# A change to a kernel

A Trainium2 kernel in raw Bass. Each change is traced through the code before it is run; then its result is given, and at the end why.

## The inputs

From the reference program:

~~~python
kernel_name = 'mk_perceiver_d4_seqx_r8_5e0c7f'
~~~

The reference program's inputs, by name, type and shape:

~~~text
x: float32 [128, 32, 128]
ctx_2048: float32 [128, 257, 256]
mask_BxS2_if0: int32 [128, 257]
L0_xattn_W_in: float32 [128, 128]
L0_xattn_b_in: float32 [128]
L0_xattn_g_res: float32 [128]
L0_xattn_g_init: float32 [256]
L0_attn_Wq: float32 [128, 128]
L0_attn_Wk: float32 [128, 32]
L0_attn_Wv: float32 [128, 32]
L0_attn_Wo: float32 [128, 128]
L0_ffn_w_q: float32 [128, 2048]
L0_ffn_bn_gamma: float32 [2048]
L0_ffn_bn_beta: float32 [2048]
L0_ffn_keys: float32 [8, 32, 2, 128]
L0_ffn_down_embed: float32 [1024, 128]
L0_ffn_up_embed: float32 [1024, 128]
L1_xattn_w_qkv: float32 [384, 128]
L1_xattn_w_proj: float32 [128, 128]
L1_xattn_b_proj: float32 [128]
L1_attn_W_in: float32 [128, 512]
L1_attn_conv_w: float32 [256, 1, 4]
L1_attn_W_x: float32 [256, 32]
L1_attn_W_dt: float32 [16, 256]
L1_attn_b_dt: float32 [256]
L1_attn_W_Bp: float32 [16, 256]
L1_attn_D_param: float32 [256]
L1_attn_W_out: float32 [256, 128]
L1_ffn_W_fc: float32 [512, 128]
L1_ffn_ln_w: float32 [512]
L1_ffn_ln_b: float32 [512]
L1_ffn_W_proj: float32 [128, 512]
L2_xattn_Wq: float32 [128, 1024]
L2_xattn_Wkv: float32 [256, 2048]
L2_xattn_null_kv: float32 [2, 64]
L2_xattn_Wout: float32 [1024, 128]
L2_xattn_ln_scale: float32 [128]
L2_xattn_ln_bias: float32 [128]
L2_attn_Wq: float32 [128, 128]
L2_attn_bq: float32 [128]
L2_attn_Wk: float32 [128, 128]
L2_attn_bk: float32 [128]
L2_attn_Wv: float32 [128, 128]
L2_attn_bv: float32 [128]
L2_attn_temperature: float32 [16, 1, 1]
L2_ffn_w1: float32 [512, 128]
L2_ffn_b1: float32 [512]
L2_ffn_w2: float32 [128, 512]
L2_ffn_b2: float32 [128]
L3_xattn_W_in: float32 [128, 128]
L3_xattn_b_in: float32 [128]
L3_xattn_g_res: float32 [128]
L3_xattn_g_init: float32 [256]
L3_attn_Wf: float32 [128, 1, 1]
L3_attn_Wi: float32 [128, 1, 1]
L3_attn_Wh: float32 [128, 1, 1]
L3_ffn_W_lin: float32 [128, 128]
L3_ffn_b_lin: float32 [128]
L3_ffn_gate_w: float32 [8, 128]
L3_ffn_left: float32 [8, 128, 4]
L3_ffn_right: float32 [8, 4, 128]
~~~

## The kernel

This version passes the check below. Parts that the changes do not touch are left out, as marked.

~~~python
from contextlib import ExitStack
import concourse.bass as bass
import numpy as np
from concourse import mybir
F32 = mybir.dt.float32
BF16 = mybir.dt.bfloat16
I32 = mybir.dt.int32
U32 = mybir.dt.uint32
ALU = mybir.AluOpType
ACT = mybir.ActivationFunctionType
X = mybir.AxisListType.X
XY = mybir.AxisListType.XY
ds = bass.ds
B, SEQ, D = 128, 32, 128
CTX, CD = 257, 256
P = 128
BT = P // SEQ
TILES = B * SEQ // P
HEADS = 16
# ... lines 20 to 50 left out
class Core:
    def __init__(self, nc, dram, ctx):
        self.nc, self.dram, self.sems = nc, dram, []
# ... lines 54 to 58 left out
        self.eps = ctx.enter_context(nc.sbuf_tensor("eps", [P, 1], F32))
        self.half = ctx.enter_context(nc.sbuf_tensor("minus_half", [P, 1], F32))
        self.psum = ctx.enter_context(nc.psum_tensor("psum", [P, 8, 512], F32))
    def c(self, name):
        return self.const[:, CONST_AT[name]:CONST_AT[name] + CONST_WIDTHS[name]]
    def sem(self, name):
        handle = self.nc.alloc_semaphore(name=name)
        self.sems.append(handle)
        return handle
# ... lines 68 to 71 left out
class Front:
    def __init__(self, core, stage, name, S, bank, transposed=True, rms=False, pack=1, xn=None):
        nc = core.nc
        self.core, self.nc, self.S, self.bank, self.rms, self.pack = core, nc, S, bank, rms, pack
        sb = lambda n, w: stage.enter_context(nc.sbuf_tensor(f"{name}_front_{n}_sb", [P, S, w], F32))
# ... lines 77 to 79 left out
            self.xnT = sb("xnT", P)
        self.moments, self.rstd_done, self.normed, self.turned, self.xnT_done = (
            core.sem(f"{name}_front_{n}") for n in ("moments", "rstd_done", "normed", "turned", "xnT_done"))
# ... lines 83 to 86 left out
    def dve_moments(self, dve, n, only=None):
# ... lines 88 to 93 left out
    def pool_rstd(self, pool, n, only=None):
# ... lines 95 to 99 left out
        eps, half = spread_s(self.core.eps), spread_s(self.core.half)
# ... lines 101 to 108 left out
        self.nc.gpsimd.tensor_tensor(self.rstd[:, lo:hi, :], column(0), half, ALU.pow).then_inc(self.rstd_done, count)
    def dve_normalise(self, dve, n, only=None):
# ... lines 111 to 114 left out
    def pe_transpose(self, pe, n, only=None):
# ... lines 116 to 119 left out
    def act_copy(self, act, n, only=None):
# ... lines 121 to 125 left out
def load(eng, items, sem):
    for dst, src in items:
        eng.dma_start(dst, src).then_inc(sem, 16)
    return 16 * len(items)
# ... lines 130 to 144 left out
def start(core):
    nc, dram = core.nc, core.dram
    LOADS = 4
    with ExitStack() as st:
        sb = lambda n, shape, dt=F32: st.enter_context(nc.sbuf_tensor(f"start_{n}", shape, dt))
# ... lines 150 to 164 left out
        const_in, x_in, lens_in, plug_out, plug_in = (
            core.sem(n) for n in ("const_in", "x_in", "lens_in", "plug_out", "plug_in"))
        plug_done, pos_done, pick_done, scanned, mat_done = (
            core.sem(n) for n in ("plug_done", "pos_done", "pick_done", "scanned", "mat_done"))
        ctx_in = [core.sem(f"ctx_in{q}") for q in range(LOADS)]
        squared, summed_part, summed, rs_done = (core.sem(n) for n in (
# ... lines 171 to 174 left out
        def _(sp):
# ... lines 176 to 182 left out
            sp.dma_start(plug_all[:, :], flat.to_broadcast([P, B * SEQ])).then_inc(plug_in, 16)
# ... lines 184 to 215 left out
        def _(dve):
# ... lines 217 to 242 left out
            nc.vector.tensor_scalar(ms[:, 1, :], ms[:, 0, :], 1.0 / CD, LN_EPS, ALU.mult, ALU.add).then_inc(summed, 1)
# ... lines 244 to 261 left out
def depool_cross(core, name):
    nc, dram = core.nc, core.dram
    S = 4
    GROUPS = TILES // S
    with ExitStack() as st:
        sb = lambda n, shape, dt=F32: st.enter_context(nc.sbuf_tensor(f"{name}_{n}", shape, dt))
# ... lines 268 to 272 left out
        xnT = sb("xnT", [D, 3, S, P])
# ... lines 274 to 277 left out
        w_in, rows_in, w_done, xnT_done, patch_done, centred, out_done, added = (core.sem(f"{name}_{n}") for n in (
# ... lines 279 to 284 left out
        def _(sp):
            load(sp, [(g_init[:, :], dram[f"{name}_g_init"][:, 0:D].to_broadcast([P, D])),
                      (b_in[:, :], dram[f"{name}_b_in"].to_broadcast([P, D]))], rows_in)
            load(sp, [(w[:, :], dram[f"{name}_W_in_T"]), (g_res[:, :], dram[f"{name}_g_res"])], w_in)
# ... lines 289 to 312 left out
        def _(act):
# ... lines 314 to 319 left out
            for g in range(GROUPS):
# ... lines 321 to 325 left out
                nc.scalar.copy(xnT[:, g % 3, :, :], turn_bank(g)).then_inc(xnT_done, 1)
# ... lines 327 to 350 left out
        def _(pe):
# ... lines 352 to 358 left out
            def out(g):
                pe.wait_ge(patch_done, g + 1)
                if g >= 2:
                    pe.wait_ge(added, g - 1)
                pe.wait_ge(xnT_done, g + 1)
                for s in range(S):
                    nc.tensor.matmul(out_bank(g)[:, s, :], core.depool[:, g * S + s, :], patch[:, g * S + s, :], start=True,
                                     stop=False)
                    last = nc.tensor.matmul(out_bank(g)[:, s, :], xnT[:, g % 3, s, :], w[:, :], start=False, stop=True)
                last.then_inc(out_done, 1)
# ... lines 369 to 379 left out
def rotary_attention(core, name):
    nc, dram = core.nc, core.dram
    W = 4
    with ExitStack() as st:
        sb = lambda n, shape, dt=F32: st.enter_context(nc.sbuf_tensor(f"{name}_{n}", shape, dt))
# ... lines 385 to 400 left out
        (w_in, zeroed, projected, v_done, roped, masked, scored, shifted, exped, summed, normal, turned, probT_done,
         mixed, mixT_done, out_done, added) = (core.sem(f"{name}_{n}") for n in (
# ... lines 403 to 406 left out
        def _(sp):
            load(sp, [(w_qk[:, :, :], dram[f"{name}_Wqk"]), (w_o[:, :, :], dram[f"{name}_Wo"])], w_in)
            sp.wait_ge(zeroed, 1)
            load(sp, [(w_v[:, g, 8 * g:8 * g + 8], dram[f"{name}_Wv"][:, 8 * g:8 * g + 8]) for g in range(G)], w_in)
# ... lines 411 to 432 left out
        def _(act):
# ... lines 434 to 436 left out
            def exp(t, s):
                act.wait_ge(shifted, t + 1)
                nc.scalar.activation(prob[:, s, :, :], prob[:, s, :, :], ACT.Exp).then_inc(exped, 1)
# ... lines 440 to 446 left out
            def step(t, j, live):
                if live(0):
                    front.act_copy(act, t - j, only=j)
                if live(3):
# ... lines 451 to 460 stand in the diff
            rope = core.c("rope").rearrange("p (f w) -> p f w", f=4)
            band = core.c("band").rearrange("p (a w) -> p a w", a=1).to_broadcast([P, HEADS, SEQ])
            def add_band(t, s):
# ... lines 464 to 507 left out
        def _(pe):
            def project(t, s):
                pe.wait_ge(front.xnT_done, t + 1)
                for f in range(4):
                    nc.tensor.matmul(bank_b(s)[:, f * P:(f + 1) * P], w_qk[:, f, :], front.xnT[:, s, :], start=True, stop=True)
                for b in range(BT):
                    for g in range(G):
                        last = nc.tensor.matmul(bank_a(s)[32 * g:32 * g + 32, b * 32:(b + 1) * 32],
                                                front.xnT[:, s, b * 32:(b + 1) * 32], w_v[:, g, :], start=True, stop=True)
# ... lines 517 to 536 left out
            def out(t, s):
                pe.wait_ge(mixT_done, t + 1)
                for h in range(G):
                    last = nc.tensor.matmul(bank_a(s)[:, 0:D], mixT[:, s, h, :], w_o[:, h, :], start=(h == 0), stop=(h == G - 1))
                last.then_inc(out_done, 1)
            def step(t, j, live):
# ... lines 543 to 545 left out
                    front.pe_transpose(pe, t - j, only=j)
                if live(3):
                    turn(t - 3, (j - 3) % W)
                if live(0):
# ... lines 550 to 558 stand in the diff
    nc, dram = core.nc, core.dram
    H, K, TOP, KG = 8, 32, 8, 16
    E = K * K
    with ExitStack() as outer:
        keep = lambda n, shape, dt=F32: outer.enter_context(nc.sbuf_tensor(f"{name}_{n}", shape, dt))
# ... lines 564 to 567 left out
        experts_in = core.sem(f"{name}_experts_in")
        query_keys(core, name, w_sim, b_sim, down, up, experts_in)
        S, RING = 2, 4
        sb = keep
# ... lines 572 to 588 left out
        HALVES, HALF = 2, E // 2
        raw_prob = lambda k: core.psum[:, 4 + k, :]
        half = lambda t, k: t[:, k * HALF:(k + 1) * HALF]
        shifted_mean = sb("shifted_mean", [P, S])
        front = Front(core, outer, f"{name}2", S, lambda s: core.psum[:, 7, 0:P])
        (centred, simmed, sims_ready, topped, paired, valued, squared, cubed, tanhed, gelued, bested, cut, exped, inverted, shared, biased, summed, probs, used, kept,
         mixed, out_done) = (core.sem(f"{name}_{n}") for n in (
             "centred", "simmed", "sims_ready", "topped", "paired", "valued", "squared", "cubed", "tanhed", "gelued", "bested", "cut", "exped", "inverted", "shared", "biased", "summed", "probs", "used",
             "kept", "mixed", "out_done"))
        block = outer.enter_context(nc.Block())
# ... lines 599 to 643 left out
        def _(act):
# ... lines 645 to 658 left out
            def phase(t, s, before, after):
                for h in range(H):
# ... lines 661 to 663 left out
                    for k in range(HALVES):
                        act.wait_ge(kept, (t * H + h - 1 + RING) * HALVES + k + 1)
                        nc.scalar.activation(raw_prob(k), half(sums[:, h % RING, :, :].rearrange("p i j -> p (i j)"), k),
# ... lines 667 to 690 left out
        def _(dve):
# ... lines 692 to 723 left out
            def phase(t, s, before, after):
                o = 1 - s
                for h in range(H):
# ... lines 727 to 729 left out
                    for k in range(HALVES):
                        dve.wait_ge(probs, (t * H + h) * HALVES + k + 1)
                        nc.vector.scalar_tensor_tensor(
                            half(prob[:, h % RING, :], k), half(sums[:, h % RING, :, :].rearrange("p i j -> p (i j)"), k),
# ... lines 734 to 767 left out
        def _(pe):
            def sim(t, s):
                pe.wait_ge(front.xnT_done, t + 1)
                nc.tensor.matmul(SIMS, front.xnT[:, s, :], w_sim[:, :], start=True, stop=True).then_inc(simmed, 1)
# ... lines 772 to 811 left out
def query_keys(core, name, w_sim, b_sim, down, up, experts_in):
    nc, dram = core.nc, core.dram
    CHUNK, KG, K = 8, 16, 32
    TOKENS = B * SEQ
    with ExitStack() as st:
        sb = lambda n, shape, dt=F32: st.enter_context(nc.sbuf_tensor(f"{name}_keys_{n}", shape, dt))
# ... lines 818 to 837 left out
        (wq_in, filled, gram_done, mean_done, row_made, row_done, outer_made, cov_done, cov_w, cov_w_done,
         stats_made, var_done, rstd_q, keys_done, keys_b_done, sim_made, b_made) = (core.sem(f"{name}_{n}") for n in names)
# ... lines 840 to 923 left out
def context_attention(core, name):
    nc, dram = core.nc, core.dram
    KEYS = CTX + SEQ
    scale = 8 ** -0.5
    with ExitStack() as outer:
        keep = lambda n, shape, dt=F32: outer.enter_context(nc.sbuf_tensor(f"{name}_{n}", shape, dt))
# ... lines 930 to 932 left out
        v_rows = nc.dram_tensor(f"{name}_v_rows", (B, SEQ, D), F32).ap()
        w_proj = keep("w_proj", [D, D])
        b_proj = keep("b_proj", [1, D])
        w_in, v_sent = core.sem(f"{name}_w_in"), core.sem(f"{name}_v_sent")
# ... lines 937 to 957 left out
        k_in = [core.sem(f"{name}_k_in{b}") for b in range(BT)]
        v_in = [core.sem(f"{name}_v_in{b}") for b in range(BT)]
        ends_in = [core.sem(f"{name}_ends_in{pair}") for pair in range(BT // 2)]
        (zeroed, prepared, scored, maxed, exped, ended, inverted, spread_out, turned0, turned1, turned_tail, copied0, copied1,
         end_copied, mixed, joined, out_done) = (core.sem(f"{name}_{n}") for n in (
             "zeroed", "prepared", "scored", "maxed", "exped", "ended", "inverted", "spread_out", "turned0", "turned1", "turned_tail",
             "copied0", "copied1", "end_copied", "mixed", "joined", "out_done"))
        block = outer.enter_context(nc.Block())
# ... lines 966 to 1007 left out
        def _(pool):
            def prepare(t, b):
                pool.wait_ge(scored, t * BT + b - BT + 1 + BT)
                cols = slice(b * SEQ, (b + 1) * SEQ)
# ... lines 1012 to 1014 left out
            def spread_inverse(t, b):
                pool.wait_ge(inverted, t * BT + b + 1)
                pool.wait_ge(mixed, t * BT + b - 1 + 2)
                nc.gpsimd.tensor_tensor(
                    inv_bd[:, b % 2, :, :, :],
                    inv[:, b % 2, :].rearrange("p (g h d) -> p g h d", h=1, d=1).to_broadcast([P, G, G, 8]),
                    core.c("group").rearrange("p (g h d) -> p g h d", g=1, d=1).to_broadcast([P, G, G, 8]),
                    ALU.mult).then_inc(spread_out, 1)
            def copy_end(t, b):
                ones = core.ones[:, 0:KEYS - 2 * P].rearrange("p (g w) -> p g w", g=1).to_broadcast([P, G, KEYS - 2 * P])
                pool.wait_ge(exped, t * BT + b + 1)
                nc.gpsimd.tensor_tensor(end[:, b % 2, :, 0:KEYS - 2 * P], prob[:, b % 2, :, 2 * P:KEYS], ones,
                                        ALU.mult).then_inc(ended, 1)
# ... lines 1028 to 1036 stand in the diff
            prepare(0, 1)
            over_tiles(pool, tile)
        @block.scalar
        def _(act):
# ... lines 1041 to 1095 left out
        def _(pe):
            def score(t, b):
                pe.wait_ge(k_in[b], (t + 1) * 16)
                pe.wait_ge(prepared, t * BT + b + 1)
                for g in range(G):
                    rows = slice(32 * g, 32 * g + 32)
                    ins = nc.tensor.matmul(scores(g), q_bd[rows, b % 2, :, :].rearrange("p j w -> p (j w)"),
                                           k_all[rows, b, :], start=True, stop=True)
# ... lines 1104 to 1163 left out
def own_qkv(core, name, qT, kT, v, v_rows, v_sent, scale, w_in, w_proj, b_proj):
    nc, dram = core.nc, core.dram
    S, U = 8, 2
    with ExitStack() as st:
        w = st.enter_context(nc.sbuf_tensor(f"{name}_w", [D, 3 * D], F32))
        front = Front(core, st, name, S, lambda s: core.psum[:, s // 4, s % 4 * P:s % 4 * P + P], pack=4)
        made, q_done, kv_done = (core.sem(f"{name}_own_{n}") for n in ("made", "q_done", "kv_done"))
        block = st.enter_context(nc.Block())
        @block.sync
        def _(sp):
            load(sp, [(w[:, :], dram[f"{name}_w_qkv_T"]), (w_proj[:, :], dram[f"{name}_w_proj_T"]),
# ... lines 1175 to 1202 left out
        def _(pe):
            pe.wait_ge(w_in, 48)
            pe.sem_inc(q_done, U)
            with pe.Fori(0, TILES // S) as it:
                front.pe_transpose(pe, it * S)
                for u in range(U):
                    xnT = front.xnT[:, 4 * u:4 * u + 4, :].rearrange("p s w -> p (s w)")
                    pe.wait_ge(front.xnT_done, it * S + 4 * u + 4)
                    pe.wait_ge(q_done, it * U + u + 1)
                    nc.tensor.matmul(core.psum[:, 2 + u, :], w[:, 0:D], xnT, start=True, stop=True)
# ... lines 1213 to 1217 left out
def gated_scan(core, name):
    nc, dram = core.nc, core.dram
    W, C, N, R = 4, 2, 512, 16
# ... lines 1221 to 1223 left out
    with ExitStack() as st:
        sb = lambda n, shape, dt=F32: st.enter_context(nc.sbuf_tensor(f"{name}_{n}", shape, dt))
# ... lines 1226 to 1240 left out
        xnT = sb("xnT", [D, 2, N])
# ... lines 1242 to 1244 left out
        (cleared, wts_in, scaled, u_made, u_done, z_made, z_done, low_made, low_done, dt_made, b_made, soft_in, soft_done,
         ub_done, y_done, out_done, added) = (core.sem(f"{name}_{n}") for n in (
# ... lines 1247 to 1274 left out
        def _(act):
            def turn_copy(t):
                act.wait_ge(front.turned, (t + 1) * W)
                nc.scalar.copy(xnT[:, t % 2, :], x_bank).then_inc(front.xnT_done, 1)
# ... lines 1279 to 1294 left out
            def gates(t):
                if t >= 3:
                    act.wait_ge(y_done, t - 2)
                for c in range(C):
                    act.wait_ge(u_made, t * C + c + 1)
# ... lines 1300 to 1359 left out
        def _(pe):
# ... lines 1361 to 1372 left out
            def convolve(t):
# ... lines 1374 to 1376 left out
                for c in range(C):
# ... lines 1378 to 1381 left out
                    last.then_inc(u_made, 1)
            def gate(t):
                for c in range(C):
                    nc.tensor.matmul(z_bank(c), w_in[:, C + c, :], xnT[:, t % 2, :], start=True, stop=True).then_inc(z_made, 1)
            def widen(t):
# ... lines 1387 to 1392 left out
                for c in range(C):
                    rows = slice(32 * c, 32 * c + 32)
                    nc.tensor.matmul(dt_bank(c), w_low[rows, :], low[rows, t % 2, :], start=True, stop=True).then_inc(dt_made, 1)
                for c in range(C):
                    rows = slice(64 + 32 * c, 96 + 32 * c)
                    nc.tensor.matmul(u_bank(c), w_low[rows, :], low[rows, t % 2, :], start=True, stop=True).then_inc(b_made, 1)
# ... lines 1399 to 1426 left out
def ternary_ffn(core, name):
    nc, dram = core.nc, core.dram
    W, FIRST, H = 4, 8, 512
    C = H // P
    with ExitStack() as st:
        sb = lambda n, shape, dt=F32: st.enter_context(nc.sbuf_tensor(f"{name}_{n}", shape, dt))
# ... lines 1433 to 1442 left out
        xnT = sb("xnT", [D, W, P])
# ... lines 1444 to 1453 left out
        (fc_in, proj_in, ln_in, masses, summed, fc_done, proj_done, scaled, mean_done, centred, bias_made, bias_done, xnT_done, wide,
         gelued, h_moments, h_rstd_done, turned, hT_done, out_done, biased, added) = (core.sem(f"{name}_{n}") for n in (
# ... lines 1456 to 1459 left out
        live = lambda t: 0 <= t < TILES
        @block.sync
        def _(sp):
            load(sp, [(w_fc[:, :], dram[f"{name}_W_fc_T"])], fc_in)
            load(sp, [(w_proj[:, :, :], dram[f"{name}_W_proj_T"])], proj_in)
            load(sp, [(ln_w[:, :], dram[f"{name}_ln_w"]), (ln_b[:, :], dram[f"{name}_ln_b"])], ln_in)
        @block.gpsimd
        def _(pool):
            front.pool_rstd(pool, 0, only=range(0, FIRST))
            pool.wait_ge(bias_done, 1)
            for t in range(TILES):
# ... lines 1471 to 1473 left out
                nc.gpsimd.tensor_tensor(h_rstd[:, t, :], h_var[:, t, :], core.half[:, :], ALU.pow).then_inc(h_rstd_done, 1)
# ... lines 1475 to 1479 left out
        def _(act):
            def turn_copy(t):
                act.wait_ge(front.turned, t + 1)
                nc.scalar.copy(xnT[:, t % W, :], turn_bank(t)).then_inc(xnT_done, 1)
# ... lines 1484 to 1555 left out
        def _(pe):
# ... lines 1557 to 1561 left out
            def widen(t):
# ... lines 1563 to 1565 left out
                nc.tensor.matmul(wide_bank(t), xnT[:, t % W, :], w_fc[:, :], start=True, stop=True).then_inc(wide, 1)
# ... lines 1567 to 1573 left out
            def out(t):
                pe.wait_ge(hT_done, t + 1)
                if t >= 2:
                    pe.wait_ge(added, t - 1)
                for c in range(C):
                    last = nc.tensor.matmul(out_bank(t), hT[:, t % W, c, :], w_out[:, c, :], start=(c == 0), stop=(c == C - 1))
                last.then_inc(out_done, 1)
# ... lines 1581 to 1607 left out
def wide_context_attention(core, name):
    with ExitStack() as outer:
        keep = lambda n, shape, dt=F32: outer.enter_context(core.nc.sbuf_tensor(f"{name}_{n}", shape, dt))
        m_h = keep("m_h", [D, HEADS, CD])
        wv_rows = keep("wv_rows", [P, 2, HEADS, 64])
        wo_pairs = keep("wo_pairs", [P, HEADS // 2, D])
        w_null = keep("w_null", [D, HEADS])
        v_null = keep("v_null", [HEADS, D])
# ... lines 1616 to 1640 stand in the diff
        @block.sync
# ... lines 1642 to 1655 stand in the diff
                front.pool_rstd(pool, 0, only=c)
        @block.scalar
        def _(act):
            for k in range(BANKS):
                act.wait_ge(front.turned, PACK * (k + 1))
                nc.scalar.copy(xnT[:, PACK * k:PACK * (k + 1), :],
                               core.psum[:, k, :].rearrange("p (s w) -> p s w", w=P)).then_inc(front.xnT_done, 1)
            for k in range(8):
                act.wait_ge(m_made, k + 1)
                nc.scalar.activation(m_h[:, 2 * k:2 * k + 2, :], core.psum[:, k, :].rearrange("p (h c) -> p h c", h=2),
                                     ACT.Copy, scale=F ** -0.5).then_inc(m_out, 1)
            act.wait_ge(null_made, 1)
            nc.scalar.activation(w_null[:, :].rearrange("p (j c) -> p c j", j=G),
                                 core.psum[:, 0, 0:HEADS].rearrange("p (c j) -> p c j", j=G), ACT.Copy,
                                 scale=F ** -0.5).then_inc(w_null_done, 1)
            nc.scalar.copy(v_null[:, :], core.psum[0:HEADS, 0, P:2 * P])
            act.wait_ge(tokens_made, 1)
            nc.scalar.copy(null_tok[:, :, :, :], NULL.rearrange("p (t j c) -> p t j c", t=TILES, j=G))
        @block.vector
        def _(dve):
# ... lines 1676 to 1680 left out
            front.dve_normalise(dve, 0, only=chunks[-1])
            dve.wait_ge(null_in, 16)
            for s in range(2):
                for g in range(2):
# ... lines 1685 to 1698 stand in the diff
            pe.wait_ge(qk_in, 32)
            for k in range(8):
                pe.wait_ge(front.xnT_done, k + 1)
                for i in range(2):
# ... lines 1703 to 1718 stand in the diff
            for h in range(HEADS):
# ... lines 1720 to 1738 stand in the diff
    KB = 8
    PIECES = HEADS
    TAIL = (BT + 1) * HEADS
    sb = lambda n, shape, dt=F32: st.enter_context(nc.sbuf_tensor(f"{name}_{n}", shape, dt))
    ctxT = sb("ctxT", [P, BT, 2, CTX])
    ctx = sb("ctx", [P, BT, KB, CD])
# ... lines 1745 to 1761 left out
    mix_bank = lambda r: core.psum[:, 4 + r, 0:2 * P]
    q_bank = lambda k: core.psum[:, 5 + k % 4 % 3, 2 * P:4 * P]
    OUT = core.psum[:, 4, 2 * P:3 * P]
# ... lines 1765 to 1771 stand in the diff
         "lastT_done", "last_out", "mixed", "mix_out", "v_made", "v_copied", "tail_in", "out_done", "z_copied", "z_done", "z_used"))
    block = st.enter_context(nc.Block())
    CTX_DMAS = 1 + G
# ... lines 1775 to 1784 left out
        return [(t + 2, i, p) for i in range(4)] if after == 2 else []
    @block.sync
    def _(sp):
# ... lines 1788 to 1794 stand in the diff
            row = dram["ctx_2048"][ds(seq, 1), :, :].rearrange("a m c -> (a m) c")
            sp.dma_start(ctxT[:, b, :, :], dram["ctx_T"][ds(seq, 1), :, :].rearrange("a (k c) m -> c (a k) m", c=P)).then_inc(
                ctx_in[b], 16)
# ... lines 1798 to 1800 left out
        def send_tail(t, p):
            sp.wait_ge(out_done, t + 1)
            sp.dma_start(tail_w[0:BT * HEADS, :],
                         last_rows[ds(t * BT, BT), :, :, :, :].rearrange("b r g s e -> (b r g s) e")).then_inc(tail_in, 16)
# ... lines 1805 to 1812 left out
        def load_null(first, count, done):
            for j in range(G):
                for b in range(BT):
                    sp.dma_start(null_all[j * SEQ:(j + 1) * SEQ, first:first + count, b, :],
                                 null_tok[b * SEQ:(b + 1) * SEQ, first:first + count, j, :]).then_inc(done, 16)
        load_ctx(0, 0)
        load_null(0, 1, null_first)
        for b in range(1, BT):
# ... lines 1821 to 1826 stand in the diff
                    load_ctx(t + 1, b)
            send_tail(t, p)
            if after:
# ... lines 1830 to 1832 left out
    def _(pool):
        def add_normalised(t):
# ... lines 1835 to 1837 left out
            nc.gpsimd.tensor_tensor(z_var[:, 1:2], z_var[:, 0:1], core.half[:, :], ALU.pow)
# ... lines 1839 to 1957 left out
    def _(pe):
        tokens = lambda t: xnT[:, ds(t, 1), :].rearrange("p a w -> p (a w)")
        def q_piece(t, k):
# ... lines 1961 to 1964 left out
            for i in range(2):
                last = nc.tensor.matmul(q_bank(k)[:, i * P:(i + 1) * P], m_h[:, 2 * j + i, c * P:(c + 1) * P], tokens(t),
                                        start=True, stop=True)
            last.then_inc(q_made, 1)
        def score(t, b, p, s, before, groups=range(2)):
# ... lines 1970 to 1983 left out
        def values(t):
            pe.wait_ge(mix_out, (t + 1) * BT)
            for a in range(HEADS // 2):
                for c in range(2):
                    for e in range(2):
                        i, r = divmod(2 * a + e, G)
                        last = nc.tensor.matmul(pair_v(a, e), wv_rows[:, c, 2 * a + e, :], mixed_ctx[:, r, c * G + i, :],
# ... lines 1991 to 1993 left out
        def output(t):
            for a in range(HEADS // 2):
                nc.tensor.matmul(OUT, mixed_v[:, a, :], wo_pairs[:, a, :], start=(a == 0), stop=False)
            pe.wait_ge(tail_in, (t + 1) * 16 * TAIL_DMAS)
            nc.tensor.matmul(OUT, tailT[:, :], tail_w[:, :], start=False, stop=True).then_inc(out_done, 1)
        def mix(t, b):
            pe.wait_ge(turned, 2 * (t * BT + b) + 2)
            for c in range(2):
                for k in range(KB):
                    for r in range(G):
                        rows = slice(32 * r, 32 * r + 32)
                        last = nc.tensor.matmul(mix_bank(r)[:, c * P:(c + 1) * P], ctx[rows, b, k, c * P:(c + 1) * P],
                                                probT[rows, b % 2, k, :, :].rearrange("p g n -> p (g n)"), start=(k == 0),
# ... lines 2007 to 2040 left out
        for k in range(PIECES):
            q_piece(0, k)
        for k in range(4):
# ... lines 2044 to 2050 stand in the diff
        output(TILES - 1)
def folded_attention(core, name):
    nc, dram = core.nc, core.dram
    W, S = 4, 4
    CH = S * BT
    STEPS = TILES // S
    with ExitStack() as st:
        sb = lambda n, shape, dt=F32: st.enter_context(nc.sbuf_tensor(f"{name}_{n}", shape, dt))
        qkv_dram = nc.dram_tensor(f"{name}_qkv_scratch", (3, B, SEQ * D), F32).ap()
        out_dram = nc.dram_tensor(f"{name}_out_scratch", (B, SEQ * D), F32).ap()
# ... lines 2061 to 2067 left out
        rows = sb("rows", [P, 2, 3, CH, SEQ])
# ... lines 2069 to 2076 left out
        res = sb("res", [P, B, SEQ])
# ... lines 2078 to 2081 left out
        (w_in, projected, qkv_done, masked, scored, shifted, exped, summed, shared, turned, qbd_done, mixed,
         res_done, back_in, last_in, q4_done) = (core.sem(f"{name}_{n}") for n in (
             "w_in", "projected", "qkv_done", "masked", "scored", "shifted", "exped", "summed", "shared", "turned",
             "qbd_done", "mixed", "res_done", "back_in", "last_in", "q4_done"))
        rows_in, stored, res_stored = ([core.sem(f"{name}_{n}{i}") for i in range(2)] for n in ("rows_in", "stored", "res_stored"))
# ... lines 2087 to 2090 left out
        def _(sp):
# ... lines 2092 to 2095 left out
            def load_rows(step, half):
                for f in range(3):
                    sp.dma_start(rows[:, half, f, :, :], folded(qkv_dram[f, ds(step * CH, CH), :])).then_inc(
                        rows_in[half], 16)
# ... lines 2100 to 2102 left out
            def store_res(step, half):
                sp.wait_ge(res_done, (step + 1) * S)
                sp.dma_start(folded(out_dram[ds(step * CH, CH), :]), res[:, ds(step * CH, CH), :]).then_inc(
                    res_stored[half], 16)
            def load_back(step, half, sem):
                sp.wait_ge(res_stored[half], 8 * (step - half) + 16)
                sp.dma_start(back[:, ds(step * S, S), :], plain(out_dram[ds(step * CH, CH), :])).then_inc(sem, 16)
            load(sp, [(w[:, :], dram[f"{name}_Wqkv"]), (bias[:, :], dram[f"{name}_bqkv"].to_broadcast([P, 3 * D])),
# ... lines 2111 to 2116 left out
            for half in range(2):
                sp.wait_ge(stored[half], 48 * STEPS // 2)
# ... lines 2119 to 2125 left out
            with sp.Fori(1, STEPS // 2 - 1) as pair:
                for half in range(2):
                    rows_free(pair * 2 + half)
                    load_rows(pair * 2 + half + 2, half)
                    store_res(pair * 2 + half, half)
                    load_back(pair * 2 + half - 1, 1 - half, back_in)
# ... lines 2132 to 2134 left out
            load_back(STEPS - 1, 1, last_in)
        @block.gpsimd
        def _(pool):
# ... lines 2138 to 2140 left out
            def mask(t, j, live):
                s, here = j % W, slice(j % S * BT, (j % S + 1) * BT)
# ... lines 2143 to 2146 left out
                a, m = spread(rows[:, j // S, 1, here, :], head4[:, :], SEQ)
                nc.gpsimd.tensor_tensor(k4[:, s, :, :, :], a, m, ALU.mult)
                a, m = spread(rows[:, j // S, 2, here, :], core.c("group"), SEQ)
# ... lines 2150 to 2166 left out
        def _(act):
            def turn_copy(t, j, live):
                front.act_copy(act, t - j, only=j)
            def spread_q(t, j, live):
# ... lines 2171 to 2175 left out
                q = rows[:, j // S, 0, j % S * BT:(j % S + 1) * BT, :].rearrange("p b (a w) -> p b a w", a=1)
                nc.scalar.copy(q4[:, s, :, :, :], q.to_broadcast([P, BT, G, SEQ])).then_inc(q4_done, 1)
            def exp(t, s):
                act.wait_ge(shifted, t + 1)
                nc.scalar.activation(prob[:, s, :, :], bank_b(s).rearrange("p (a w) -> p a w", w=SEQ),
                                     ACT.Exp).then_inc(exped, 1)
# ... lines 2182 to 2185 left out
            def step(t, j, live):
# ... lines 2187 to 2190 left out
                if live(0):
                    exp(t, j % W)
# ... lines 2193 to 2195 left out
        def _(dve):
# ... lines 2197 to 2232 left out
            dve.wait_ge(last_in, 16)
# ... lines 2234 to 2282 left out
def quantised_ffn(core, name):
    nc, dram = core.nc, core.dram
    W, CHUNK, H = 4, 8, 512
# ... lines 2286 to 2288 left out
    with ExitStack() as st:
        sb = lambda n, shape, dt=F32: st.enter_context(nc.sbuf_tensor(f"{name}_{n}", shape, dt))
# ... lines 2291 to 2318 left out
        peaks_turned, tops, peaks_spread = (core.sem(f"{name}_{n}") for n in ("peaks_turned", "tops", "peaks_spread"))
        (w_in, bias_in, parts_done, parts_out, bq_in, peaks_w, w_done, peaks_x, x_rounded, turned, qT_done, wide,
         gelued, peaks_h, h_rounded, turned2, hT_done, out_done, added) = (core.sem(f"{name}_{n}") for n in (
# ... lines 2322 to 2353 left out
        def _(dve):
# ... lines 2355 to 2383 left out
            def round_weights():
# ... lines 2385 to 2388 left out
                for i, (wq, _) in enumerate(both):
                    nc.vector.tensor_scalar(wq, w_tmp[:, i, :], ROUND, None, ALU.subtract).then_inc(w_done, 1)
# ... lines 2391 to 2509 left out
def min_gru(core, name):
    nc, dram = core.nc, core.dram
    U, HALF, CHUNK = 8, 4, 8
    N = TILES // U * P
    with ExitStack() as st:
        sb = lambda n, shape, dt=F32: st.enter_context(nc.sbuf_tensor(f"{name}_{n}", shape, dt))
        w = sb("w", [D, 3])
        neg = sb("neg", [D, 2])
        half = sb("half", [D, 2])
        diags = sb("diags", [D, 3, D])
        xnT = sb("xnT", [P, U, N])
# ... lines 2521 to 2533 left out
        (w_in, negated, weighed, xnT_done, exps, softs, grew, diff_done, gates, states, out_done, added) = (
            core.sem(f"{name}_{n}") for n in ("w_in", "negated", "weighed", "xnT_done", "exps", "softs", "grew", "diff_done", "gates",
# ... lines 2536 to 2551 left out
        def _(act):
            def exp(u):
                act.wait_ge(front.turned, 4 * u + 4)
                nc.scalar.copy(xnT[:, u, :], turn_bank(u)).then_inc(xnT_done, 1)
                nc.scalar.activation(size[:, u % HALF, :], turn_bank(u), ACT.Abs).then_inc(xnT_done, 1)
                act.drain()
                for k in range(2):
                    nc.scalar.activation(soft[:, u % HALF, k, :], size[:, u % HALF, :], ACT.Exp,
                                         scale=neg[:, k:k + 1]).then_inc(exps, 1)
# ... lines 2561 to 2584 left out
        def _(dve):
            def weigh():
# ... lines 2587 to 2589 left out
                nc.vector.tensor_tensor(neg[:, :], w[:, 0:2], half[:, :], ALU.min).then_inc(negated, 1)
# ... lines 2591 to 2669 left out
def lora_experts(core, name):
    nc, dram = core.nc, core.dram
    S, E, R = 4, 8, 4
    ER = E * R
    GROUPS = TILES // S
    with ExitStack() as st:
        sb = lambda n, shape, dt=F32: st.enter_context(nc.sbuf_tensor(f"{name}_{n}", shape, dt))
# ... lines 2677 to 2694 left out
        xnT = sb("xnT", [D, 3, S, P])
        shifted_mean = sb("shifted_mean", [P, 2 * S, 2])
        (zeroed, w_in, centred, biased, xnT_done, gated, shifted, exped, weighted, turned, narrowT_done, out_done, added, stored) = (core.sem(f"{name}_{n}") for n in (
# ... lines 2698 to 2704 left out
        def _(sp):
# ... lines 2706 to 2709 left out
            rows = dram["out"].rearrange("(t p) d -> p t d", p=P)
            for g in range(GROUPS):
                sp.wait_ge(added, g + 1)
                sp.dma_start(rows[:, g * S:(g + 1) * S, :], core.x[:, g * S:(g + 1) * S, :]).then_inc(stored, 16)
# ... lines 2714 to 2739 left out
        def _(act):
# ... lines 2741 to 2750 left out
            def turn_copy(g, v):
# ... lines 2752 to 2754 left out
                nc.scalar.copy(xnT[:, g % 3, :, :], turn_bank(v).rearrange("p (s w) -> p s w", s=S)).then_inc(xnT_done, 1)
            def exp(g):
                act.wait_ge(shifted, g + 1)
                nc.scalar.activation(gate[:, :, :], gate[:, :, :], ACT.Exp).then_inc(exped, 1)
            def step(g, v, live):
# ... lines 2760 to 2763 left out
                if live(0):
                    exp(g)
# ... lines 2766 to 2828 left out
        def _(pe):
# ... lines 2830 to 2834 left out
            def gate_and_left(g, v):
                pe.wait_ge(xnT_done, g + 1)
                for s in range(S):
                    last = nc.tensor.matmul(gates(v)[:, s, :], xnT[:, g % 3, s, :], w_gate[:, :], start=True, stop=True)
# ... lines 2839 to 2843 left out
            def out(g, v, waits):
                if waits:
                    pe.wait_ge(added, g - 1)
                pe.wait_ge(narrowT_done, g + 1)
                for s in range(S):
                    nc.tensor.matmul(made(v)[:, s, :], xnT[:, g % 3, s, :], w[:, :], start=True, stop=False)
                    last = nc.tensor.matmul(made(v)[:, s, :], narrowT[:, v, :], right[:, s, :], start=False, stop=True)
                last.then_inc(out_done, 1)
# ... lines 2852 to 2864 left out
        core = Core(nc, dram, ctx)
# ... lines 2866 to 2884 left out
def layouts(v):
    a = {"constants": constants(), "x": v["x"].reshape(B * SEQ, D), "ctx_2048": v["ctx_2048"],
         "mask_BxS2_if0": v["mask_BxS2_if0"]}
    for n in ("L0_xattn", "L3_xattn"):
# ... lines 2889 to 2891 left out
        a[f"{n}_g_init"] = v[f"{n}_g_init"].reshape(1, CD)
    pair = np.arange(D) ^ 1
    wk = np.repeat(v["L0_attn_Wk"].reshape(D, G, 1, 8), G, axis=2).reshape(D, D)
    wq = v["L0_attn_Wq"]
    a["L0_attn_Wqk"] = np.stack([wq, wq[:, pair], wk, wk[:, pair]], axis=1)
# ... lines 2897 to 2921 left out
    a["L1_ffn_ln_w"] = v["L1_ffn_ln_w"].reshape(4, P).T
    a["L1_ffn_ln_b"] = v["L1_ffn_ln_b"].reshape(4, P).T
    F = 64
# ... lines 2925 to 2931 stand in the diff
    a["L2_xattn_null_kv_T"] = v["L2_xattn_null_kv"].T
    a["L2_xattn_ln_scale"] = v["L2_xattn_ln_scale"].reshape(1, D)
    a["L2_xattn_ln_bias"] = v["L2_xattn_ln_bias"].reshape(1, D)
    a["L2_xattn_ctx_last_T"] = v["ctx_2048"][:, CTX - 1, :].T.reshape(2, P, B).transpose(1, 0, 2)
# ... lines 2936 to 2949 left out
def kernel(**inputs):
# ... lines 2951 to 2954 left out
    dram = {k: nc.dram_tensor(f"{k}_dram", a.shape, mybir.dt.from_np(a.dtype), kind="ExternalInput").ap()
            for k, a in arrays.items()}
    dram["out"] = nc.dram_tensor("out_dram", (B * SEQ, D), F32, kind="ExternalOutput").ap()
    program(nc, dram)
    got = run_bass_kernel_spmd(nc, [{f"{k}_dram": a for k, a in arrays.items()}], core_ids=[0])
    return got.results[0]["out_dram"].reshape(B, SEQ, D)
~~~

## The check

Each version is built for the chip and then run in the instruction-level simulator with its race detector on. The run must end, and the outputs must be finite and agree with the reference within bounds. A version can fail by a data race, a semaphore race, a deadlock, NaN or inf, wrong values, a read of memory that it has not written, or a refusal by the build. The simulator fills memory that was never written with NaN and refuses most reads of bytes that still belong to an earlier tile.

## Change 1, to the kernel above

~~~diff
--- before.py
+++ after.py
@@ -451,10 +451,10 @@
                     turn_copy(t - 3, (j - 3) % W)
                 if live(0):
                     v_copy(t, j)
+                if live(2):
+                    exp(t - 2, (j - 2) % W)
                 if live(3):
                     mix_copy(t - 3, (j - 3) % W)
-                if live(2):
-                    exp(t - 2, (j - 2) % W)
             pipelined(act, W, -1, 4, step)
         @block.vector
         def _(dve):
@@ -550,9 +550,10 @@
                     project(t, j)
                 if live(3):
                     mix(t - 3, (j - 3) % W)
-                    out(t - 3, (j - 3) % W)
                 if live(1):
                     score(t - 1, (j - 1) % W)
+                if live(3):
+                    out(t - 3, (j - 3) % W)
             pe.wait_ge(w_in, 16 * (2 + G))
             pipelined(pe, W, -1, 4, step)
 def product_key_experts(core, name):
@@ -1028,9 +1029,9 @@
             def tile(t, before, last):
                 for b in range(BT):
                     copy_end(t, b)
-                    spread_inverse(t, b)
                     if ahead(t, b, last, 2):
                         prepare(*ahead(t, b, last, 2))
+                    spread_inverse(t, b)
             nc.gpsimd.memset(end[:, :, :, :], 0.0)
             nc.gpsimd.memset(v_end[:, :, :, :, :], 0.0).then_inc(zeroed, 1)
             prepare(0, 0)
@@ -1616,25 +1617,26 @@
         xnT = keep("xnT", [D, TILES, P])
         null_tok = keep("null_tok", [P, TILES, G, 4])
         last_rows = core.nc.dram_tensor(f"{name}_last_rows", (B, G, 2, 2, D), F32).ap()
-        folded_weights_and_tokens(core, name, m_h, w_null, v_null, last_rows, xnT, null_tok)
-        wide_attention(core, name, outer, m_h, wv_rows, wo_pairs, v_null, last_rows, xnT, null_tok)
-def folded_weights_and_tokens(core, name, m_h, w_null, v_null, last_rows, xnT, null_tok):
+        rows_out = core.sem(f"{name}_rows_out")
+        folded_weights_and_tokens(core, name, m_h, wv_rows, wo_pairs, w_null, v_null, last_rows, rows_out, xnT, null_tok)
+        wide_attention(core, name, outer, m_h, wv_rows, wo_pairs, v_null, last_rows, rows_out, xnT, null_tok)
+def folded_weights_and_tokens(core, name, m_h, wv_rows, wo_pairs, w_null, v_null, last_rows, rows_out, xnT, null_tok):
     nc, dram = core.nc, core.dram
     F, CHUNK, PACK = 64, 8, 4
     BANKS = TILES // PACK
     with ExitStack() as st:
         sb = lambda n, shape, dt=F32: st.enter_context(nc.sbuf_tensor(f"{name}_{n}", shape, dt))
-        wq, wk, wv, wo = sb("wq", [F, HEADS, D]), sb("wk", [F, HEADS, CD]), sb("wv", [F, HEADS, CD]), sb("wo", [F, HEADS, D])
+        wq, wk, wo = sb("wq", [F, HEADS, D]), sb("wk", [F, HEADS, CD]), sb("wo", [F, HEADS, D])
         null = sb("null", [F, 2])
-        u_h = sb("u_h", [P, 2, HEADS, D])
+        last_v = sb("last_v", [P, HEADS // 2, B])
         diag = sb("diag", [F, HEADS * HEADS])
         ctx_last = sb("ctx_last", [P, 2, B])
         rows = sb("rows", [B, HEADS, D])
         front = Front(core, st, name, TILES, lambda s: core.psum[:, s // PACK, s % PACK * P:s % PACK * P + P], transposed=False)
-        (qk_in, vo_in, null_in, last_in, diag_done, m_made, m_out, u_made, u_out, null_made, w_null_done, rows_made, rows_done,
-         rows_out, tokens_made) = (core.sem(f"{name}_{n}") for n in (
-             "qk_in", "vo_in", "null_in", "last_in", "diag_done", "m_made", "m_out", "u_made", "u_out", "null_made",
-             "w_null_done", "rows_made", "rows_done", "rows_out", "tokens_made"))
+        (qk_in, vo_in, null_in, last_in, diag_done, m_made, m_out, last_made, last_kept, null_made, w_null_done, rows_made, rows_done,
+         tokens_made) = (core.sem(f"{name}_{n}") for n in (
+             "qk_in", "vo_in", "null_in", "last_in", "diag_done", "m_made", "m_out", "last_made", "last_kept", "null_made",
+             "w_null_done", "rows_made", "rows_done", "tokens_made"))
         block = st.enter_context(nc.Block())
         chunks = [range(c, c + CHUNK) for c in range(0, TILES, CHUNK)]
         NULL = core.psum[:, 2, :]
@@ -1642,14 +1644,14 @@
         def _(sp):
             load(sp, [(wq[:, :, :], dram[f"{name}_WqT"]), (wk[:, :, :], dram[f"{name}_WkT"])], qk_in)
             load(sp, [(null[:, :], dram[f"{name}_null_kv_T"])], null_in)
-            load(sp, [(wv[:, :, :], dram[f"{name}_WvT"]), (wo[:, :, :], dram[f"{name}_Wo"])], vo_in)
+            load(sp, [(wv_rows[:, :, :, :], dram[f"{name}_Wv_rows"]), (wo_pairs[:, :, :], dram[f"{name}_Wo_pairs"]),
+                      (wo[:, :, :], dram[f"{name}_Wo"])], vo_in)
             load(sp, [(ctx_last[:, :, :], dram[f"{name}_ctx_last_T"])], last_in)
             sp.wait_ge(rows_done, 4)
             for s in range(2):
                 for g in range(2):
                     h = 8 * s + 4 * g
                     sp.dma_start(last_rows[:, :, g, s, :], rows[:, h:h + 4, :]).then_inc(rows_out, 16)
-            sp.wait_ge(rows_out, 64)
         @block.gpsimd
         def _(pool):
             for c in chunks:
@@ -1685,14 +1687,15 @@
                     first = (8 * s + 4 * g) * HEADS + 2 * g + s
                     nc.vector.tensor_copy(diag[:, first:first + 3 * (HEADS + G) + 1:HEADS + G],
                                           null[:, 1:2].to_broadcast([F, G])).then_inc(diag_done, 1)
-            for k in range(8):
-                dve.wait_ge(u_made, k + 1)
-                nc.vector.tensor_copy(u_h[:, k // 4, k % 4 * 4:k % 4 * 4 + 4, :],
-                                      core.psum[:, k, :].rearrange("p (h e) -> p h e", h=4)).then_inc(u_out, 1)
-            for k in range(4):
+            for k in range(2):
+                dve.wait_ge(last_made, k + 1)
+                nc.vector.tensor_copy(last_v[:, 4 * k:4 * k + 4, :],
+                                      core.psum[:, k, :].rearrange("p (a m) -> p a m", a=4)).then_inc(last_kept, 1)
+            for k in range(2):
                 dve.wait_ge(rows_made, k + 1)
-                nc.vector.tensor_copy(rows[:, 4 * k:4 * k + 4, :],
-                                      core.psum[:, 4 + k, :].rearrange("p (h e) -> p h e", h=4)).then_inc(rows_done, 1)
+                for e in range(2):
+                    nc.vector.tensor_copy(rows[:, 8 * k + e:8 * k + 8:2, :],
+                                          core.psum[:, 4 + 2 * e + k, :].rearrange("p (a d) -> p a d", a=4)).then_inc(rows_done, 1)
         @block.tensor
         def _(pe):
             front.pe_transpose(pe, 0)
@@ -1703,16 +1706,26 @@
                     last = nc.tensor.matmul(core.psum[:, k, i * CD:(i + 1) * CD], wq[:, 2 * k + i, :], wk[:, 2 * k + i, :],
                                             start=True, stop=True)
                 last.then_inc(m_made, 1)
-            pe.wait_ge(vo_in, 32)
-            for k in range(8):
-                c, h = k // 4, k % 4 * 4
+            pe.wait_ge(vo_in, 48)
+            pe.wait_ge(last_in, 16)
+            for k in range(2):
                 pe.wait_ge(m_out, k + 1)
                 for i in range(4):
-                    last = nc.tensor.matmul(core.psum[:, k, i * D:(i + 1) * D], wv[:, h + i, c * P:(c + 1) * P],
-                                            wo[:, h + i, :], start=True, stop=True)
-                last.then_inc(u_made, 1)
+                    for c in range(2):
+                        last = nc.tensor.matmul(core.psum[:, k, i * B:(i + 1) * B],
+                                                wv_rows[:, c, 8 * k + 2 * i:8 * k + 2 * i + 2, :].rearrange("p h f -> p (h f)"),
+                                                ctx_last[:, c, :], start=(c == 0), stop=(c == 1))
+                last.then_inc(last_made, 1)
+            pe.wait_ge(m_out, 8)
+            for k in range(2):
+                pe.wait_ge(last_kept, k + 1)
+                for i in range(4):
+                    for e in range(2):
+                        half = slice(e * F, (e + 1) * F)
+                        last = nc.tensor.matmul(core.psum[:, 4 + 2 * e + k, i * D:(i + 1) * D], last_v[half, 4 * k + i, :],
+                                                wo_pairs[half, 4 * k + i, :], start=True, stop=True)
+                last.then_inc(rows_made, 1)
             pe.wait_ge(null_in, 16)
-            pe.wait_ge(u_out, 1)
             for h in range(HEADS):
                 nc.tensor.matmul(core.psum[:, 0, h:h + 1], wq[:, h, :], null[:, 0:1], start=True, stop=True)
             pe.wait_ge(diag_done, 4)
@@ -1720,19 +1733,11 @@
                 last = nc.tensor.matmul(core.psum[0:HEADS, 0, P:2 * P], diag[:, h * HEADS:(h + 1) * HEADS], wo[:, h, :],
                                         start=(h == 0), stop=(h == HEADS - 1))
             last.then_inc(null_made, 1)
-            pe.wait_ge(u_out, 8)
-            pe.wait_ge(last_in, 16)
-            for k in range(4):
-                for c in range(2):
-                    last = nc.tensor.matmul(core.psum[:, 4 + k, :], ctx_last[:, c, :],
-                                            u_h[:, c, 4 * k:4 * k + 4, :].rearrange("p h e -> p (h e)"),
-                                            start=(c == 0), stop=(c == 1))
-                last.then_inc(rows_made, 1)
             pe.wait_ge(w_null_done, 1)
             for t in range(TILES):
                 last = nc.tensor.matmul(NULL[:, t * HEADS:(t + 1) * HEADS], xnT[:, t, :], w_null[:, :], start=True, stop=True)
             last.then_inc(tokens_made, 1)
-def wide_attention(core, name, st, m_h, wv_rows, wo_pairs, v_null, last_rows, xnT, null_tok):
+def wide_attention(core, name, st, m_h, wv_rows, wo_pairs, v_null, last_rows, rows_out, xnT, null_tok):
     nc, dram = core.nc, core.dram
     KEYS = CTX + 1
     LN2_EPS = 1e-6
@@ -1765,7 +1770,6 @@
     pair_v = lambda a, e: core.psum[64 * e:64 * e + 64, 4 + a // 2, a % 2 * P:a % 2 * P + P]
     last_dram = nc.dram_tensor(f"{name}_last_probs", (P, P), F32).ap()
     ctx_in = [core.sem(f"{name}_ctx_in{b}") for b in range(BT)]
-    wv_in = core.sem(f"{name}_wv_in")
     (ln_in, zeroed, tail_zeroed, q_made, q_out, null_first, null_rest, scored, maxed, exped, turned, lastT_done, last_out, mixed, mix_out,
      v_made, v_copied, tail_in, out_done, z_copied, z_done, z_used) = (core.sem(f"{name}_{n}") for n in (
          "ln_in", "zeroed", "tail_zeroed", "q_made", "q_out", "null_first", "null_rest", "scored", "maxed", "exped", "turned",
@@ -1788,7 +1792,6 @@
         load(sp, [(ln_scale[:, :], dram[f"{name}_ln_scale"].to_broadcast([P, D])),
                   (ln_bias[:, :], dram[f"{name}_ln_bias"].to_broadcast([P, D])),
                   (tail_w[BT * HEADS:TAIL, :], v_null[:, :])], ln_in)
-        load(sp, [(wv_rows[:, :, :, :], dram[f"{name}_Wv_rows"]), (wo_pairs[:, :, :], dram[f"{name}_Wo_pairs"])], wv_in)
         def load_ctx(t, b):
             sp.wait_ge(mixed, t * BT + b + 1)
             seq = t * BT + b
@@ -1821,6 +1824,7 @@
             load_ctx(0, b)
         load_null(1, TILES - 1, null_rest)
         sp.wait_ge(zeroed, 1)
+        sp.wait_ge(rows_out, 64)
         def tile(t, p, before, after):
             if after:
                 for b in range(BT - 1):
@@ -2044,7 +2048,6 @@
             q_piece(1, k)
         for s in range(2):
             score(0, 0, 0, s, False)
-        pe.wait_ge(wv_in, 32)
         over_tiles(pe, tile)
         values(TILES - 1)
         pe.wait_ge(v_copied, 4 * TILES)
@@ -2925,7 +2928,6 @@
     heads = lambda w: w.reshape(-1, HEADS, F).transpose(2, 1, 0)
     a["L2_xattn_WqT"] = heads(v["L2_xattn_Wq"])
     a["L2_xattn_WkT"] = heads(v["L2_xattn_Wkv"][:, 0:HEADS * F])
-    a["L2_xattn_WvT"] = heads(v["L2_xattn_Wkv"][:, HEADS * F:])
     a["L2_xattn_Wv_rows"] = v["L2_xattn_Wkv"][:, HEADS * F:].reshape(2, P, HEADS, F).transpose(1, 0, 2, 3)
     a["L2_xattn_Wo_pairs"] = v["L2_xattn_Wout"].reshape(HEADS // 2, P, D).transpose(1, 0, 2)
     a["L2_xattn_Wo"] = v["L2_xattn_Wout"].reshape(HEADS, F, D).transpose(1, 0, 2)
~~~

### Trace

1. The diff in order.
 - `rotary_attention` ACT: `exp(t - 2)` moves ahead of `mix_copy(t - 3)`.
 - `rotary_attention` PE: `score(t - 1)` moves between `mix(t - 3)` and `out(t - 3)`.
 - `context_attention` Pool: `prepare` (two ahead) moves before `spread_inverse`.
 - Folded stage: `wv` and `u_h` go, `last_v` comes; `wv_rows` and `wo_pairs` are loaded here under `vo_in` (now 48); `rows_out` is created by the caller, and its wait leaves this stage.
 - Folded DVE and PE: `last_v` through banks 0-1, `rows` through banks 4-7; the `u_out` waits go.
 - `wide_attention`: `wv_in` goes; `sp.wait_ge(rows_out, 64)` stands after the first loads.
 - `layouts`: `WvT` goes.

2. Rotary, ACT and PE. Does the new order close a cycle? At t=3, PE does mix(0), score(2), out(0), and ACT does exp(1), then mix_copy(0). `exp` waits `shifted >= 2`, which comes from score(1), issued at the PE's previous step. `out(0)` waits `mixT_done >= 1`, from mix_copy(0), behind exp(1). A cycle would need the Vector engine to place the residual add of tile 0 ahead of the shift of tile 1 or the rope of tile 2. Those lines (464-507) are left out. The printed lines show no cycle. In steady state score and out use different s values (2 and 0), so no shared slot appears in print.

3. Context, Pool. Does `prepare(n+2)` now overwrite `q_bd[b % 2]` while score(n) reads it? It follows `copy_end(n)`, which does `pool.wait_ge(exped, t * BT + b + 1)`; the exponential of n comes after the scores of n, so the reader is finished. `spread_inverse(n)` only moves later, still ahead of `copy_end(n+1)`. Its wait on `mixed` concerns an earlier mix, so delaying it behind `prepare`, whose dependency is score(n), adds no printed cycle.

4. Weights. `wv_rows` [128,2,16,64] and `wo_pairs` come from `keep` in the caller, so they outlive both stages. Three loads give 48, and PE waits `vo_in, 48`. The later stage's PE readers follow on the same engine, so removing `wv_in` leaves them covered.

5. `last_v` arithmetic. For k=0, i=0, lhsT is heads 0 and 1 over c, [128,128], and rhs is `ctx_last[:, c, :]`; two c steps accumulate 128 columns. Four i fill 512 fp32, one bank. Each group finishes before the next starts in that bank. The copy takes 4 pairs to `last_v[:, 4k:4k+4]`. Bank k is free because `m_out >= k + 1`.

6. `rows` arithmetic. For e=1, k=1, i=3, the head in `last_v[64:128, 7]` and `wo_pairs[64:128, 7]` is 15; the output is bank 7, columns 384-512. The copy goes to `rows[:, 9:16:2]`, heads 9, 11, 13, 15. This agrees. Can two row tiles write one bank together, which the Trainium skill names as a PSUM collision? e=0 uses banks 4 and 5, e=1 banks 6 and 7, so they never share. `rows_done` gets 2×2 = 4, as SP expects. `m_out >= 8` frees banks 4-7.

7. The removed `u_out` waits. Bank 0 is rewritten by the null matmuls; PE has already passed `last_kept >= 2`, so DVE has read banks 0 and 1. NULL is bank 2, free since `m_out >= 8`. This closes.

8. `rows_out`. The sends are `sp.dma_start(last_rows[...], rows[:, h:h + 4, :]).then_inc(rows_out, 16)`, four of them. `rows` belongs to the folded stage's `st`. The old stage held SP at 64 before leaving; now it leaves with the reads of `rows` possibly in flight, and `st` gives the bytes back. Who writes those bytes next, and is that writer ordered?

9. Addresses per partition, from the base after the kept tensors. wq 8192, wk 16384, wo 8192: 32768. null 8: 32776. last_v 8×128×4 = 4096: 36872. diag 1024: 37896. ctx_last 1024: 38920. `rows` 16×128×4 = 8192: about [38920, 47112), give or take small padding. `wide_attention` allocates afterwards in `outer` from the same base: ctxT 4×2×257×4 = 8224, then ctx 4×8×256×4 = 32768, up to 40992. So ctx slot b=3, [32800, 40992), covers the first 2 KiB of `rows`, and the tensors declared after ctx (left out) cover the rest.

10. First writer. SP runs `load_ctx(0, 0)`, `load_null`, then `for b in range(1, BT): load_ctx(0, b)`, and only after those and `sp.wait_ge(zeroed, 1)` comes `sp.wait_ge(rows_out, 64)`. `load_ctx(0, 3)` waits only `mixed`, which nothing ties to `rows_out`. Writers on other engines into the bytes past 40992, such as clears or early query copies, never wait on `rows_out`.

11. Does queue order rescue the SP pair? The Trainium skill on DMA says one SDMA engine's queue lets a later completed descriptor imply that earlier reads finished, but nothing orders DMAs across the 16 engines, and the ordering an author has is the completion semaphore. The send reads partitions in 2 KiB pieces and the context load has another shape, so same-engine placement is not shown. Compute writes into the remaining 6 KiB that have waited for no later SP load get no help from a queue. A block's end may join the engines, but no engine has waited for `rows_out` by then. Within `last_rows` itself the moved wait is sound: `send_tail` comes after it.

12. Weighing. The value arithmetic, banks and counts hold. The hidden Vector order in the rotary stage leaves a small chance of a deadlock. The strongest finding is the read of `rows` still pending while its freed bytes are rewritten by the next stage, with no ordering on any schedule. If the detector or the block exit treats DMAs as drained, the version would pass. The forecast is a data race.

Verdict before the run: it fails with a data race (chance of passing: 24 in 100).

### Result

The version failed with a data race.

~~~text
RaceCondition: Single-core race (core 0)
WRITE(L2_xattn_q_ctx) without proper synchronization with prior op READ(L2_xattn_rows) that updates L2_xattn_rows_out to 32, but this WRITE only waited on L2_xattn_rows_out >= 0 since its last clear or decrement (64 increments before that are not counted). The prior op is SDMA packets on HWDGE queue of SP (qSPDynamicHW) engines 0,1,2,3,4,5,6,7,8,9,10,11,12,13,14,15 (#570 on engine 0).
Prior Instruction I-8710 :  SP DMACopy out=[dt.float32@L2_xattn_last_rows_set+256:[[512, 512], [1, 1], [1, 128]]] in=[dt.float32@L2_xattn_rows_set+512:[[2048, 128], [128, 4], [1, 128]]] queue=qSPDynamicHW mode=Copy oob_is_err=True cce_op=AluOpType.bypass single_packet=False ant_dge_precooked=False  update:S[L2_xattn_rows_out]+=16
Current Instruction I-11584 : DVE TensorCopy wait:S[L2_xattn_q_made]>=1 out=[dt.float32@L2_xattn_q_ctx_set:[[8192, 128], [512, 4], [1, 64]]] in=[dt.float32@psum_set+2816:[[4096, 128], [32, 4], [128, 2], [1, 32]]]  update:S[L2_xattn_q_out]++1
~~~

## Trying a fix

Steps 8 and 10 found it: the second `rows` send, I-8710, takes `rows_out` to 32, while DVE's `q_ctx` write, I-11584, waits only `q_made` >= 1. SP must hold 64 before the folded block ends, covering every later writer; the late wait then becomes redundant.

~~~diff
--- before.py
+++ after.py
@@ -1653,4 +1653,5 @@
                     h = 8 * s + 4 * g
                     sp.dma_start(last_rows[:, :, g, s, :], rows[:, h:h + 4, :]).then_inc(rows_out, 16)
+            sp.wait_ge(rows_out, 64)
         @block.gpsimd
         def _(pool):
@@ -1825,5 +1826,4 @@
         load_null(1, TILES - 1, null_rest)
         sp.wait_ge(zeroed, 1)
-        sp.wait_ge(rows_out, 64)
         def tile(t, p, before, after):
             if after:
~~~

Four sends of 16 give exactly 64, so SP leaves the folded block with all reads of `rows` finished, and the block's end carries that to DVE, as in the passing kernel. `send_tail` stays ordered behind the sends on SP. No memory is added, and the sends wait only on `rows_done` 4, which DVE reaches without SP, so no cycle appears. The remaining risk is a second fault in the wide stage or later, hidden until now. Chance of passing: 89 in 100.

The patched version passed the check.

The run confirms that the wait inside the folded block ends the race; the patched version was not run on a chip. It cures the fault and gives up only the overlap of the four sends with the next stage's start. No run tested the removal of the late wait alone. "SP must hold 64" is too strong: `rows` from `keep` would also separate the bytes, given space. "which DVE reaches without SP" is false: DVE and PE need SP's loads, though SP issues them before it waits. That the block's end orders DVE is likely, not printed.

## Why change 1 failed

The rule, from the Trainium skill on DMA: the full completion count tells that a DMA has finished; a compute engine that rewrites the DMA's source must be ordered after its reads, which that count shows. Before the change, SP's wait for 64 stood inside the folded block and protected every later use of the freed bytes, on whichever engine.

A chip has no ordering either: if the send is still reading, `last_rows` can receive query data. No chip run shows how often.

The trace in hindsight. The forecast was right. Steps 8, 9 and 10 decided it, and they hold: pending reads of `rows`, freed bytes, and step 10's "early query copies", the very kind of writer that the message names.

Which tensors follow `ctx` in step 9, and so where `q_ctx` begins, rests on left-out lines. Its figures fit the message: the second send's source is about [40968, 43016), and `ctx` ends at about 40992, so `q_ctx` can begin inside it. Step 10's SP pair, `load_ctx(0, 3)` against the sends, is not in the message, and no run isolates it.

Step 2's doubt about a rotary deadlock rested on the unprinted Vector order. The patched version keeps that reorder and passes, so the doubt is settled for the simulator.

To carry over. When a change moves a DMA completion wait out of the stage that owns the DMA's SBUF source, check every engine of the next stage for a first write into those freed bytes; a later wait on the issuing queue does not hold the other engines.
